# A change to a kernel

A Trainium2 kernel in raw Bass. Each change is traced through the code before it is run; then its result is given, and at the end why.

## The inputs

From the reference program:

~~~python
kernel_name = 'mk_flamingo_gated_d1_seqx_r8_2be15c'
~~~

The reference program's inputs, by name, type and shape:

~~~text
x: float32 [8, 128, 128]
ctx_1024: float32 [8, 128, 128]
g_xattn: float32 [1]
g_ffn: float32 [1]
L0_xattn_Wq: float32 [128, 128]
L0_xattn_bq: float32 [128]
L0_xattn_Wkv: float32 [128, 256]
L0_xattn_bkv: float32 [256]
L0_xattn_Wout: float32 [128, 128]
L0_xattn_bout: float32 [128]
L0_ffn_Wg: float32 [8, 128]
L0_ffn_W1: float32 [8, 512, 128]
L0_ffn_b1: float32 [8, 512]
L0_ffn_Wo: float32 [128, 256]
L0_ffn_bo: float32 [128]
~~~

## The kernel

This version passes the check below. Parts that the changes do not touch are left out, as marked.

~~~python
import concourse.bass as bass
from concourse import mybir
from contextlib import ExitStack
def flamingo_gated_block(nc, x, ctx_in, g_xattn, g_ffn, Wq, bq, Wkv, bkv, Wout, bout, Wg, W1, b1, Wo, bo, out):
    fp32, fp32r, u32 = mybir.dt.float32, mybir.dt.float32r, mybir.dt.uint32
    ALU, ACT, AX = mybir.AluOpType, mybir.ActivationFunctionType, mybir.AxisListType
    T, P, D = x.shape
    NH = 16
    HD = D // NH
    NG = 4
    HG = NH // NG
    GP = P // NG
    SCALE = float(HD) ** -0.5
    NE, H2, _ = W1.shape
    NC = H2 // P
    HH = H2 // 2
    PH = HH // NC
    LN_EPS, TOP_EPS = 1e-5, 1e-9
    T0 = 2
    RB = 4
    PAIRS = NE // 2
    es = ExitStack()
    with es:
        def sb(name, shape, dt=fp32):
            return es.enter_context(nc.sbuf_tensor(name, shape, dt))
        def sem(name):
            return es.enter_context(nc.semaphore(name))
        xs = sb("xs", [P, T, D])
        cs = sb("cs", [P, T, D])
        wq = sb("wq", [D, D])
        wkv = sb("wkv", [D, 2 * D])
# ... lines 32 to 40 left out
        gates = sb("gates", [P, 2])
        ident = sb("ident", [P, P])
        head_mask = sb("head_mask", [P, HG])
        row_mask = sb("row_mask", [P, HG])
# ... lines 45 to 49 left out
        tanh_g = sb("tanh_g", [P, 2])
        wqk = sb("wqk", [D, 2, D])
        wv = sb("wv", [D, D])
        wout_t = sb("wout_t", [D, D])
        wo_t = sb("wo_t", [D, HH])
# ... lines 55 to 60 left out
        rstd = sb("rstd", [P, T])
        xn = sb("xn", [P, 3, D])
        xcT = sb("xcT", [D, 2, 2 * P])
        qk_hi = sb("qk_hi", [D, 3, 2, P], fp32r)
        qk_lo = sb("qk_lo", [D, 3, 2, P], fp32r)
        q_hi_m = sb("q_hi_m", [D, 3, HG, P], fp32r)
        q_lo_m = sb("q_lo_m", [D, 3, HG, P], fp32r)
# ... lines 68 to 103 left out
        w_copy = sb("w_copy", [P, D])
        w1b = sb("w1b", [P, NE, NC])
        w_hi = sb("w_hi", [D, NE, H2], fp32r)
        w_lo = sb("w_lo", [D, NE, H2], fp32r)
        sig = sb("sig", [P, 3, 2, HH])
        gl = sb("gl", [P, NE - 1, HH])
        gacc = sb("gacc", [P, 2, HH])
        gsum = sb("gsum", [P, 2, HH])
        gb = sb("gb", [P, HH])
        bo_share = sb("bo_share", [P, RB, D])
        gT = sb("gT", [P, 2, 2, P])
        y = sb("y", [P, 2, D])
        ps = es.enter_context(nc.psum_tensor("ps", [P, 8, 512], fp32))
        MXB, SCB, PVB, AB, WB, OB = 0, 2, 4, 5, 6, 7
        d_x = [sem(f"d_x{n}") for n in range(2)]
        d_c = [sem(f"d_c{n}") for n in range(2)]
        d_w1 = [sem(f"d_w1_{n}") for n in range(4)]
        d_out = [sem(f"d_out{n}") for n in range(2)]
        d_g, d_wq, d_wkv, d_bqk, d_bv, d_bout, d_wout, d_wo, d_wg, d_bo, d_b1 = [
            sem(n) for n in ("d_g", "d_wq", "d_wkv", "d_bqk", "d_bv", "d_bout", "d_wout", "d_wo", "d_wg", "d_bo",
                             "d_b1")]
        (s_setup, s_AT, s_AP, s_MX, s_mT, s_SC, s_PV, s_OT, s_aT, s_OP, s_XT, s_RT, s_WT, s_FF, s_GT, s_WO) = [
            sem(n) for n in ("s_setup", "s_AT", "s_AP", "s_MX", "s_mT", "s_SC", "s_PV", "s_OT", "s_aT", "s_OP",
                             "s_XT", "s_RT", "s_WT", "s_FF", "s_GT", "s_WO")]
        (a_tanh, a_setup, a_xc, a_hi, a_exp, a_o, a_aT, a_xT, a_lg, a_re, a_wh, a_sum, a_sig, a_gT) = [
            sem(n) for n in ("a_tanh", "a_setup", "a_xc", "a_hi", "a_exp", "a_o", "a_aT", "a_xT", "a_lg", "a_re",
                             "a_wh", "a_sum", "a_sig", "a_gT")]
        (v_chain, v_masks, v_idle, v_wqk, v_bout, v_var, v_xres, v_xn, v_bq, v_v, v_lo, v_max, v_mm, v_at, v_x1, v_var2, v_xn2,
         v_x2, v_route, v_comb, v_b1, v_wo, v_wl, v_woT, v_ones, v_g, v_gb, v_gs, v_y) = [
            sem(n) for n in ("v_chain", "v_masks", "v_idle", "v_wqk", "v_bout", "v_var", "v_xres", "v_xn", "v_bq", "v_v", "v_lo",
                             "v_max", "v_mm", "v_at", "v_x1", "v_var2", "v_xn2", "v_x2", "v_route", "v_comb",
                             "v_b1", "v_wo", "v_wl", "v_woT", "v_ones", "v_g", "v_gb", "v_gs", "v_y")]
        (p_zero, p_ident, p_const, p_iota, p_rstd, p_km, p_qh, p_ql, p_rstd2, p_wa, p_acc, p_res, p_x1) = [
            sem(n) for n in ("p_zero", "p_ident", "p_const", "p_iota", "p_rstd", "p_km", "p_qh", "p_ql", "p_rstd2", "p_wa",
                             "p_acc", "p_res", "p_x1")]
        block = es.enter_context(nc.Block())
        def bc(ap, n):
            return ap.unsqueeze(2).to_broadcast([ap.shape[0], ap.shape[1], n])
        def rep(ap, n):
            return ap.unsqueeze(1).to_broadcast([ap.shape[0], n, ap.shape[1]])
        def logits_bank(t):
            return OB if t < T - 2 else WB
        def on(t):
            return 0 <= t < T
        GROUPS = (0, T0, 2 * T0, T)
        BUSY = (9, 1, 3, 2, 0, 1, 3, 3, 3)
        LAST = T * PAIRS - 1
        LAST_ADDED = 3
        EARLY = 7
        ROUTE = {EARLY: (2,), EARLY + 1: (3,), EARLY + 2: (4, 5), EARLY + 3: (6,), EARLY + 4: (7,), EARLY + 5: (8,),
                 EARLY + 6: (9, 10), EARLY + 7: (11,)}
        ROUTE_STAGES = 12
        steps = range(-2, T + 2)
        @block.sync
        def _(sp):
            xt = x.rearrange("t p d -> p t d")
            w1t = W1.rearrange("e (p c) d -> p e (c d)", c=NC)
            sp.dma_start(xs[:, 0:T0], xt[:, 0:T0]).then_inc(d_x[0], 16)
            sp.dma_start(wq[:, :], Wq).then_inc(d_wq, 16)
            sp.dma_start(bvb[:, :], bkv.partition_broadcast(P)).then_inc(d_bv, 16)
            sp.dma_start(xs[:, T0:T], xt[:, T0:T]).then_inc(d_x[1], 16)
            sp.dma_start(w1[:, 0:2, :], w1t[:, 0:2, :]).then_inc(d_w1[0], 16)
            sp.dma_start(boutb[:, :], bout.partition_broadcast(P)).then_inc(d_bout, 16)
            sp.dma_start(cs[:, T0:T], ctx_in.rearrange("t p d -> p t d")[:, T0:T]).then_inc(d_c[1], 16)
            sp.dma_start(b1s[:, :, :], b1.rearrange("e (p c) -> p e c", c=NC)).then_inc(d_b1, 16)
            sp.dma_start(wout[:, :], Wout).then_inc(d_wout, 16)
            sp.dma_start(bob[:, :], bo.partition_broadcast(P)).then_inc(d_bo, 16)
            sp.dma_start(wo[:, :], Wo).then_inc(d_wo, 16)
            sp.dma_start(wg[:, :], Wg).then_inc(d_wg, 16)
            for n in range(1, 4):
                sp.dma_start(w1[:, 2 * n:2 * n + 2, :], w1t[:, 2 * n:2 * n + 2, :]).then_inc(d_w1[n], 16)
            for t in range(T):
                sp.wait_ge(v_y, t + 1)
                sp.dma_start(out[t], y[:, t % 2, :]).then_inc(d_out[t % 2], 16)
            for n in range(2):
                sp.wait_ge(d_out[n], 16 * (T // 2))
        @block.gpsimd
        def _(pool):
            nc.gpsimd.memset(ident[:, :], 0.0).then_inc(p_zero, 1)
            pool.dma_start(gates[:, 0:1], g_xattn.partition_broadcast(P)).then_inc(d_g, 16)
            pool.dma_start(gates[:, 1:2], g_ffn.partition_broadcast(P)).then_inc(d_g, 16)
            pool.wait_ge(p_zero, 1)
            nc.gpsimd.affine_select(out=ident[:, :], in_=ident[:, :], compare_op=ALU.not_equal, fill=1.0, base=0,
                                    pattern=[[-1, P]], channel_multiplier=1).then_inc(p_ident, 1)
            nc.gpsimd.memset(half_pow[:, :], -0.5).then_inc(p_const, 1)
            def inverse_deviation(n):
                g = slice(GROUPS[n], GROUPS[n + 1])
                pool.wait_ge(v_var, n + 1)
                nc.gpsimd.tensor_tensor(rstd[:, g], var_eps[:, g], half_pow[:, g], ALU.pow).then_inc(p_rstd, 1)
# ... lines 193 to 197 left out
            pool.wait_ge(p_const, 4)
            nc.gpsimd.memset(v_pad[:, :, :, HD:HD + 1], 1.0).then_inc(p_const, 1)
            for e in range(NE):
                nc.gpsimd.memset(iota8[:, e:e + 1], float(e)).then_inc(p_iota, 1)
            def biased_w1(e):
                pool.wait_ge(v_b1, e + 1)
                w = w1[:, e, :].rearrange("p (c d) -> p c d", c=NC)
                nc.gpsimd.tensor_tensor(w, w, bc(w1b[:, e, :], D), ALU.add).then_inc(p_wa, 1)
            def masked(t):
                hm = bc(head_mask[:, :], P)
                if t == 0:
                    pool.wait_ge(v_masks, 1)
                pool.wait_ge(a_hi, 2 * t + 1)
                if t >= 2:
                    pool.wait_ge(s_MX, NG * (t - 1))
                nc.gpsimd.tensor_tensor(k_hi_m[:, t % 2], rep(qk_hi[:, t % 3, 1, :].bitcast(fp32), HG), hm,
                                        ALU.mult).then_inc(p_km, 1)
                if t >= 3:
                    pool.wait_ge(s_SC, NG * (t - 2))
                pool.wait_ge(a_hi, 2 * t + 2)
                nc.gpsimd.tensor_tensor(q_hi_m[:, t % 3], rep(qk_hi[:, t % 3, 0, :].bitcast(fp32), HG), hm,
                                        ALU.mult).then_inc(p_qh, 1)
                pool.wait_ge(v_lo, 2 * t + 1)
                nc.gpsimd.tensor_tensor(q_lo_m[:, t % 3], rep(qk_lo[:, t % 3, 0, :].bitcast(fp32), HG), hm,
                                        ALU.mult).then_inc(p_ql, 1)
                if t == 0:
                    inverse_deviation(1)
            def expert_added(t, e):
                pool.wait_ge(v_g, NE * t + e + 1)
                if e > 1:
                    pool.wait_ge(p_acc, (NE - 3) * t + e - 1)
                nc.gpsimd.tensor_tensor(gacc[:, t % 2, :], gacc[:, t % 2, :], gl[:, e - 1, :],
                                        ALU.add).then_inc(p_acc, 1)
            def bias_residual(b):
                t = RB * b
                pool.wait_ge(v_route, ROUTE_STAGES * (b + 1))
                if b:
                    pool.wait_ge(p_res, 2 * b)
                nc.gpsimd.tensor_tensor(bo_share[:, :, :], rep(bob_t[:, :], RB), bc(scomb[:, t:t + RB], D),
                                        ALU.mult).then_inc(p_res, 1)
                pool.wait_ge(p_res, 2 * b + 1)
                nc.gpsimd.tensor_tensor(x1[:, t:t + RB, :], x1[:, t:t + RB, :], bo_share[:, :, :],
                                        ALU.add).then_inc(p_res, 1)
# ... lines 241 to 248 left out
                    inverse_deviation(2)
                if i == T:
                    bias_residual(0)
                if i == T:
                    for e in range(1, 4):
                        expert_added(0, e)
                if on(i - 1):
                    t = i - 1
                    pool.wait_ge(v_var2, t + 1)
                    nc.gpsimd.tensor_tensor(rstd2[:, t % 2:t % 2 + 1], var2[:, t % 2:t % 2 + 1],
                                            half_pow[:, 0:1], ALU.pow).then_inc(p_rstd2, 1)
            for t in range(T):
                if t == RB:
                    bias_residual(1)
                for e in range(4 if t == 0 else 1, NE - 2 if t < T - 1 else LAST_ADDED + 1):
                    expert_added(t, e)
        @block.scalar
        def _(act):
            ct = ctx_in.rearrange("t p d -> p t d")
            act.dma_start(cs[:, 0:T0], ct[:, 0:T0]).then_inc(d_c[0], 16)
            act.dma_start(wkv[:, :], Wkv).then_inc(d_wkv, 16)
            act.dma_start(bqk[:, 0:1], bq.unsqueeze(1)).then_inc(d_bqk, 16)
            act.dma_start(bqk[:, 1:3], bkv.rearrange("(d two) -> d two", two=2)).then_inc(d_bqk, 16)
            act.wait_ge(d_g, 32)
            nc.scalar.activation(tanh_g[:, :], gates[:, :], ACT.Tanh).then_inc(a_tanh, 1)
            def row_sum(e, c):
                if c == 0:
                    act.wait_ge(d_w1[e // 2], 16)
                if e >= 1 or c >= 1:
                    act.wait_ge(a_sum, NC * e + c)
                nc.scalar.activation(w_copy[:, :], w1[:, e, D * c:D * (c + 1)], ACT.Copy,
                                     accum_out=wsum[:, e, c:c + 1]).then_inc(a_sum, 1)
            def high_parts(t):
                act.wait_ge(s_AP, t + 1)
                if t == 0:
                    act.wait_ge(d_bqk, 32)
                    act.wait_ge(v_bq, 1)
                if t >= 3:
                    act.wait_ge(s_SC, NG * (t - 2))
                    act.wait_ge(p_ql, t - 2)
                    act.wait_ge(v_lo, 2 * (t - 2))
                for k in (1, 0):
                    nc.scalar.activation(qk_hi[:, t % 3, k, :], ps[:, AB, k * P:(k + 1) * P], ACT.Identity,
                                         bias=bqk[:, k:k + 1]).then_inc(a_hi, 1)
            def exp(t, g):
                act.wait_ge(s_SC, NG * t + g + 1)
                if t >= 2:
                    act.wait_ge(s_PV, NG * (t - 2) + g + 1)
                nc.scalar.activation(probs[:, t % 2, g, :], ps[:, SCB + g % 2, :], ACT.Exp).then_inc(a_exp, 1)
            def logits_out(t):
                act.wait_ge(s_RT, t + 1)
                nc.scalar.copy(lg[:, t, :], ps[:, logits_bank(t), 0:NE]).then_inc(a_lg, 1)
            def router_exp(b):
                act.wait_ge(v_route, ROUTE_STAGES * b + 2)
                nc.scalar.activation(pe8[:, :, :], lsub[:, :, :], ACT.Sigmoid if b else ACT.Exp).then_inc(a_re, 1)
            def sigmoid(n):
                if n >= 3:
                    act.wait_ge(v_g, 2 * (n - 2))
                for k, e in enumerate(((0, 2),) if n < LAST else ((0, 1), (1, 2))):
                    act.wait_ge(s_FF, n + 1 + k)
                    b = 2 * (n % 3)
                    nc.scalar.activation(
                        sig[:, n % 3, e[0]:e[1], :].rearrange("p e (c h) -> p e c h", c=NC),
                        ps[:, b + e[0]:b + e[1], :].rearrange("p e (c h) -> p e c h", c=NC)[:, :, :, PH:P],
                        ACT.Sigmoid).then_inc(a_sig, 1)
            def hidden_out(t):
                act.wait_ge(s_GT, t + 1)
                if t >= 2:
                    act.wait_ge(s_WO, t - 1)
                nc.scalar.copy(gT[:, t % 2, :, :], ps[:, 6, 0:2 * P]).then_inc(a_gT, 1)
            for i in steps:
                if on(i + 2):
                    t = i + 2
                    act.wait_ge(s_AT, t + 1)
                    if t >= 2:
                        act.wait_ge(s_AP, t - 1)
                    nc.scalar.copy(xcT[:, t % 2, :], ps[:, AB, 0:2 * P]).then_inc(a_xc, 1)
                if on(i - 1):
                    t = i - 1
                    act.wait_ge(s_PV, NG * (t + 1))
                    if t >= 2:
                        act.wait_ge(s_OT, t - 1)
                    nc.scalar.copy(o_sb[:, t % 2, :, :], ps[:, PVB, :]).then_inc(a_o, 1)
                if 3 <= i < T + 1:
                    logits_out(i - 3)
                if i == T:
                    sigmoid(0)
                if on(i):
                    exp(i, 0)
                    exp(i, 1)
                if i == -1:
                    for c in range(NC):
                        row_sum(0, c)
                if i > -2 and on(i + 2):
                    row_sum(i + 2, 0)
                if on(i + 2):
                    high_parts(i + 2)
                if i > -2 and on(i + 2):
                    row_sum(i + 2, 1)
                if on(i):
                    act.wait_ge(s_WT, i + 1)
                    nc.scalar.copy(w_hi[:, i, :], ps[:, WB, :]).then_inc(a_wh, 1)
                if i == T:
                    sigmoid(1)
                    sigmoid(2)
                if on(i - 1):
                    t = i - 1
                    act.wait_ge(s_aT, t + 1)
                    if t >= 2:
                        act.wait_ge(s_OP, t - 1)
                    nc.scalar.copy(attT[:, t % 2, :], ps[:, OB, 0:P]).then_inc(a_aT, 1)
                if on(i):
                    exp(i, 2)
                if i > -2 and on(i + 2):
                    row_sum(i + 2, 2)
                if i > -2 and on(i + 2):
                    row_sum(i + 2, 3)
                if on(i):
                    exp(i, 3)
                if i == T - 2:
                    router_exp(0)
                if i == T - 1:
                    nc.scalar.activation(table[:, :], tanh_g[:, 0:1], ACT.Sigmoid)
                if i == T:
                    sigmoid(3)
                    sigmoid(4)
                if on(i - 2):
                    t = i - 2
                    act.wait_ge(s_XT, t + 1)
                    if t >= 2:
                        act.wait_ge(s_RT, t - 1)
                        act.wait_ge(v_x2, t - 1)
                    nc.scalar.copy(xn2T[:, t % 2, :], ps[:, OB, 0:P]).then_inc(a_xT, 1)
                if i == T:
                    sigmoid(5)
                if i == T + 1:
                    logits_out(T - 2)
                    sigmoid(6)
                    logits_out(T - 1)
# ... lines 388 to 395 left out
        def _(dve):
            chain = [0]
            def link(ins):
                chain[0] += 1
                ins.then_inc(v_chain, 1)
                dve.wait_ge(v_chain, chain[0])
            def statistics(n):
                tiles = range(GROUPS[n], GROUPS[n + 1])
                dve.wait_ge(d_x[n > 0], 16)
                for t in tiles:
                    last = nc.vector.bn_stats(stats[:, t, :], xs[:, t, :])
                link(last)
                for t in tiles:
                    last = nc.vector.bn_aggr(mv[:, t, :], stats[:, t, :])
                link(last)
                nc.vector.tensor_scalar(var_eps[:, tiles[0]:tiles[-1] + 1], mv[:, tiles[0]:tiles[-1] + 1, 1],
                                        LN_EPS, None, ALU.add).then_inc(v_var, 1)
            nc.vector.memset(idle[:, :], 0.0).then_inc(v_idle, 1)
            statistics(0)
            dve.wait_ge(p_ident, 1)
            nc.vector.tensor_reduce(head_mask[:, :], ident[:, :].rearrange("p (g r d) -> p r g d", g=NG, r=HG),
                                    AX.XY, ALU.add)
            nc.vector.tensor_reduce(row_mask[:, :], ident[:, :].rearrange("p (g c) -> p c g", g=NG)[:, 0:HG, :],
                                    AX.X, ALU.add).then_inc(v_masks, 1)
            link(nc.vector.tensor_reduce(group_mask[:, :], ident[:, :].rearrange("p (g c) -> p g c", g=NG),
                                         AX.X, ALU.add))
            nc.vector.tensor_copy(ones_r[:, :, :], bc(group_mask[:, :], P)).then_inc(v_ones, 1)
            def bias_shares(e):
                dve.wait_ge(a_sum, NC * (e + 1))
                if e == 0:
                    dve.wait_ge(d_b1, 16)
                link(nc.vector.tensor_tensor(w1b[:, e, :], b1s[:, e, :], wsum[:, e, :], ALU.subtract))
                nc.vector.tensor_scalar(w1b[:, e, :], w1b[:, e, :], 1.0 / D, None, ALU.mult).then_inc(v_b1, 1)
            def normalized(t):
                if t in GROUPS:
                    dve.wait_ge(p_rstd, 1 + GROUPS.index(t))
                if t >= 3:
                    dve.wait_ge(s_AT, t - 2)
                nc.vector.tensor_scalar(xn[:, t % 3, :], xs[:, t, :], mv[:, t, 0:1], rstd[:, t:t + 1],
                                        ALU.subtract, ALU.mult).then_inc(v_xn, 1)
            def biased(t):
                dve.wait_ge(a_hi, 2 * (t + 1))
                if t == 0:
                    dve.wait_ge(d_bv, 16)
                    dve.wait_ge(p_const, 5)
                if t >= 3:
                    dve.wait_ge(s_PV, NG * (t - 2))
                nc.vector.tensor_tensor(v_pad[:, t % 3, :, 0:HD],
                                        ps[:, AB, 2 * P:3 * P].rearrange("p (h c) -> p h c", c=HD),
                                        bvb[:, :].rearrange("p (h c two) -> p h c two", c=HD, two=2)[:, :, :, 1],
                                        ALU.add).then_inc(v_v, 1)
                if t >= 3:
                    dve.wait_ge(s_SC, NG * (t - 2))
                    dve.wait_ge(p_ql, t - 2)
                for k in range(2):
                    nc.vector.scalar_tensor_tensor(qk_lo[:, t % 3, k, :], ps[:, AB, k * P:(k + 1) * P],
                                                   bqk[:, k:k + 1], qk_hi[:, t % 3, k, :].bitcast(fp32),
                                                   ALU.add, ALU.subtract).then_inc(v_lo, 1)
            def maxima(t, g):
                dve.wait_ge(s_MX, NG * t + g + 1)
                if g == 0 and t >= 2:
                    dve.wait_ge(s_mT, t - 1)
                if g == 0 and t == 0:
                    dve.wait_ge(p_const, 4)
                nc.vector.tensor_reduce(neg_max[:, t % 2, GP * g:GP * g + HG],
                                        ps[:, MXB + g % 2, :].rearrange("p (r j) -> p r j", r=HG),
                                        AX.X, ALU.max, negate=True).then_inc(v_max, 1)
            def route(b, stages):
                t0 = RB * b
                L = lg[:, t0:t0 + RB, :]
                for k in stages:
                    if k > 0:
                        dve.wait_ge(v_route, ROUTE_STAGES * b + k)
                    if k == 0:
                        dve.wait_ge(a_lg, t0 + RB)
                        last = nc.vector.tensor_reduce(lmax[:, :], L, AX.X, ALU.max)
                    elif k == 1:
                        last = nc.vector.tensor_tensor(lsub[:, :, :], L, bc(lmax[:, :], NE), ALU.subtract)
                    elif k == 2:
                        dve.wait_ge(a_re, b + 1)
                        if b:
                            link(nc.vector.tensor_scalar(lsub[:, :, :], pe8[:, :, :], -1.0, 1.0, ALU.mult, ALU.add))
                            link(nc.vector.reciprocal(lsub[:, :, :], lsub[:, :, :]))
                            link(nc.vector.tensor_tensor(pe8[:, :, :], pe8[:, :, :], lsub[:, :, :], ALU.mult))
                        last = nc.vector.tensor_reduce(psum8[:, :], pe8[:, :, :], AX.X, ALU.add)
                    elif k == 3:
                        last = nc.vector.reciprocal(prec8[:, :], psum8[:, :])
                    elif k == 4:
                        last = nc.vector.tensor_tensor(pr8[:, :, :], pe8[:, :, :], bc(prec8[:, :], NE), ALU.mult)
                    elif k == 5:
                        for n in range(RB):
                            last = nc.vector.max(top8[:, n, :], pr8[:, n, :])
                    elif k == 6:
                        for n in range(RB):
                            nc.vector.max_index(idx8[:, n, :], top8[:, n, :], pr8[:, n, :])
                        last = nc.vector.tensor_tensor(s2[:, :], top8[:, :, 0], top8[:, :, 1], ALU.add)
                    elif k == 7:
                        nc.vector.tensor_copy(idxf[:, :, :], idx8[:, :, 0:2])
# ... lines 494 to 503 left out
                    elif k == 10:
                        nc.vector.tensor_tensor(scomb[:, t0:t0 + RB], w2[:, :, 0], w2[:, :, 1], ALU.add)
                        for n in range(2):
                            last = nc.vector.tensor_tensor(eq8[:, n, :, :], eq8[:, n, :, :], bc(w2[:, :, n], NE),
                                                           ALU.mult)
                    else:
                        last = nc.vector.tensor_tensor(comb[:, t0:t0 + RB, :], eq8[:, 0, :, :], eq8[:, 1, :, :],
                                                       ALU.add)
                    last.then_inc(v_route, 1)
            def gated(n):
# ... lines 514 to 516 left out
                for e in (2 * (n % PAIRS), 2 * (n % PAIRS) + 1):
                    if n < LAST or e < NE - 1:
                        dve.wait_ge(a_sig, n + 1)
                    else:
                        dve.wait_ge(a_sig, n + 2)
                    if e == 0:
                        dst = gacc[:, t % 2, :]
                        if t >= 2:
                            dve.wait_ge(v_gs, t - 1)
                    else:
                        dst = gl[:, e - 1, :]
                        if t >= 1 and e < NE - 2:
                            dve.wait_ge(p_acc, (NE - 3) * (t - 1) + e)
                    h4 = ps[:, 2 * (n % 3) + e % 2, :].rearrange("p (c h) -> p c h", c=NC)
                    nc.vector.scalar_tensor_tensor(
                        dst.rearrange("p (c h) -> p c h", c=NC), h4[:, :, 0:PH], comb[:, t, e:e + 1],
                        sig[:, n % 3, e % 2, :].rearrange("p (c h) -> p c h", c=NC),
                        ALU.mult, ALU.mult).then_inc(v_g, 1)
                    if n == LAST and e == NE - 2:
                        dve.wait_ge(p_acc, (NE - 3) * t + LAST_ADDED)
                        dve.wait_ge(v_gb, T)
                        nc.vector.tensor_tensor(gb[:, :], gb[:, :], gacc[:, t % 2, :], ALU.add).then_inc(v_gb, 1)
                if n == LAST - 1 or (n < LAST and n % PAIRS == PAIRS - 1):
                    dve.wait_ge(v_g, 2 * (n + 1))
                    nc.vector.tensor_tensor(gb[:, :], gl[:, e - 2, :], gl[:, e - 1, :], ALU.add).then_inc(v_gb, 1)
            def experts_sum(t):
                if t >= 2:
                    dve.wait_ge(s_GT, t - 1)
                if t < T - 1:
                    dve.wait_ge(v_gb, t + 1)
                    dve.wait_ge(p_acc, (NE - 3) * (t + 1))
                    nc.vector.tensor_tensor(gsum[:, t % 2, :], gb[:, :], gacc[:, t % 2, :], ALU.add).then_inc(v_gs, 1)
                else:
                    dve.wait_ge(v_gb, T + 1)
                    link(nc.vector.tensor_tensor(gb[:, :], gb[:, :], gl[:, NE - 3, :], ALU.add))
                    dve.wait_ge(v_g, NE * T)
                    nc.vector.tensor_tensor(gsum[:, t % 2, :], gb[:, :], gl[:, NE - 2, :], ALU.add).then_inc(v_gs, 1)
            def result(t):
                if t % RB == 0:
                    dve.wait_ge(p_res, 2 * (t // RB + 1))
                dve.wait_ge(s_WO, t + 1)
                if t >= 2:
                    dve.wait_ge(d_out[t % 2], 16 * (t // 2))
                nc.vector.tensor_tensor(y[:, t % 2, :], ps[:, 7, 0:D], x1[:, t, :], ALU.add).then_inc(v_y, 1)
            normalized(0)
            normalized(1)
            dve.wait_ge(d_wq, 16)
            nc.vector.tensor_scalar(wqk[:, 0, :], wq[:, :], SCALE, None, ALU.mult)
            dve.wait_ge(d_wkv, 16)
            kv = wkv[:, :].rearrange("p (d two) -> p two d", two=2)
            nc.vector.tensor_copy(wqk[:, 1, :], kv[:, 0, :])
            nc.vector.tensor_copy(wv[:, :], kv[:, 1, :]).then_inc(v_wqk, 1)
            dve.wait_ge(d_bqk, 32)
            nc.vector.tensor_scalar(bqk[:, 0:1], bqk[:, 0:1], SCALE, None, ALU.mult).then_inc(v_bq, 1)
            dve.wait_ge(v_bq, 1)
            for i in steps:
# ... lines 573 to 581 left out
                if on(i - 1):
# ... lines 583 to 585 left out
                    if t >= 2:
                        dve.wait_ge(s_aT, t - 1)
                    link(nc.vector.reciprocal(rden[:, :], o[:, :, HD]))
                    nc.vector.tensor_tensor(att[:, t % 2, :].rearrange("p (h c) -> p h c", c=HD), o[:, :, 0:HD],
                                            bc(rden[:, :], HD), ALU.mult).then_inc(v_at, 1)
                if i == T - 2:
                    route(0, range(0, 2))
                if i == T - 1:
                    route(0, range(2, 8))
                if i == T:
                    gated(1)
                    gated(2)
                if on(i + 1) and i >= 0:
                    maxima(i + 1, 2)
                if on(i + 2) and i != -1:
                    biased(i + 2)
                if i == -1:
# ... lines 603 to 645 left out
                if i == -1:
# ... lines 647 to 651 left out
                    statistics(2)
                if on(i + 4) and i >= 0:
                    normalized(i + 4)
                if i == T:
# ... lines 656 to 658 left out
                    dve.wait_ge(p_rstd2, t + 1)
                    if t >= 2:
                        dve.wait_ge(s_XT, t - 1)
                    nc.vector.tensor_scalar(xn2[:, t % 2, :], x1[:, t, :], mv2[:, t % 2, 0:1],
                                            rstd2[:, t % 2:t % 2 + 1], ALU.subtract, ALU.mult).then_inc(v_xn2, 1)
                if on(i - 2):
                    t = i - 2
                    dve.wait_ge(a_xT, t + 1)
                    link(nc.vector.tensor_scalar(x_hi[:, t, :], xn2T[:, t % 2, :], 1.0, None, ALU.add))
                    nc.vector.scalar_tensor_tensor(x_lo[:, t, :], xn2T[:, t % 2, :], 1.0,
                                                   x_hi[:, t, :].bitcast(fp32), ALU.add,
                                                   ALU.subtract).then_inc(v_x2, 1)
                if i == T - 1:
                    gated(0)
                if i == T:
                    gated(4)
                    experts_sum(0)
                    gated(5)
                if i == T + 1:
                    gated(6)
                    route(1, range(0, 2))
            for n in range(EARLY, T * PAIRS):
                gated(n)
                if n in ROUTE:
                    route(1, ROUTE[n])
                if n % PAIRS == 0:
                    experts_sum(n // PAIRS - 1)
                if n == EARLY + 1:
                    result(0)
                elif n % PAIRS == PAIRS - 1 and EARLY < n < LAST:
                    result(n // PAIRS - 1)
            experts_sum(T - 1)
            result(T - 2)
            result(T - 1)
        @block.tensor
        def _(pe):
            mm = nc.tensor.matmul
            def project(t):
                pe.wait_ge(a_xc, t + 1)
                if t == 0:
                    pe.wait_ge(v_wqk, 1)
                xT, cT = xcT[:, t % 2, 0:P], xcT[:, t % 2, P:2 * P]
                mm(ps[:, AB, 0:P], wqk[:, 0, :], xT, start=True, stop=True)
                mm(ps[:, AB, P:2 * P], wqk[:, 1, :], cT, start=True, stop=True)
                mm(ps[:, AB, 2 * P:3 * P], cT, wv[:, :], start=True, stop=True).then_inc(s_AP, 1)
                if t < 2:
                    keep_busy(BUSY[2 + 2 * t])
            def max_scores(t, g):
                n = NG * t + g
                if g == 0:
                    pe.wait_ge(p_km, t + 1)
                    if t == 0:
                        pe.wait_ge(v_ones, 1)
                if n >= 2:
                    pe.wait_ge(v_max, n - 1)
                r = slice(GP * g, GP * (g + 1))
                mm(ps[:, MXB + g % 2, :], qk_hi[r, t % 3, 0, :], k_hi_m[r, t % 2, :, :], start=True,
                   stop=True).then_inc(s_MX, 1)
            def scores(t, g):
                n = NG * t + g
                if n >= 2:
                    pe.wait_ge(a_exp, n - 1)
                if g == 0:
                    pe.wait_ge(p_ql, t + 1)
                    pe.wait_ge(v_lo, 2 * (t + 1))
                r = slice(GP * g, GP * (g + 1))
                o = ps[:, SCB + g % 2, :]
                mm(o, qk_hi[r, t % 3, 1, :], q_hi_m[r, t % 3, :, :], start=True, stop=False)
                mm(o, qk_hi[r, t % 3, 1, :], q_lo_m[r, t % 3, :, :], start=False, stop=False)
                mm(o, qk_lo[r, t % 3, 1, :], q_hi_m[r, t % 3, :, :], start=False, stop=False)
                if g == 0:
                    pe.wait_ge(v_mm, t + 1)
                mm(o, ones_r[:, g, :], max_m[:, t % 2, :, :], start=False, stop=True).then_inc(s_SC, 1)
            def weighted(t, g):
                pe.wait_ge(a_exp, NG * t + g + 1)
                if g == 0 and t >= 1:
                    pe.wait_ge(a_o, t)
                for r in range(HG):
                    last = mm(ps[GP * r:GP * (r + 1), PVB, P * g:P * (g + 1)], v_pad[:, t % 3, HG * g + r, :],
                              probs[:, t % 2, g, P * r:P * (r + 1)], start=True, stop=True)
                last.then_inc(s_PV, 1)
            def logits(t):
                pe.wait_ge(a_xT, t + 1)
                if t >= 1:
                    pe.wait_ge(a_lg, t)
                mm(ps[:, logits_bank(t), 0:NE], xn2T[:, t % 2, :], wgT[:, :], start=True, stop=True).then_inc(s_RT, 1)
            def experts(n):
                t, j = n // PAIRS, n % PAIRS
                if j == 0:
                    pe.wait_ge(v_x2, t + 1)
                if n == 0:
                    pe.wait_ge(v_max, NG * T)
                if n == 1:
                    pe.wait_ge(a_exp, NG * T)
                if n == 2:
                    pe.wait_ge(a_o, T)
                if n >= 3:
                    pe.wait_ge(v_g, 2 * (n - 2))
                if t == 0:
                    pe.wait_ge(v_wl, 2 * j + 2)
                for e in (2 * j, 2 * j + 1):
                    o = ps[:, 2 * (n % 3) + e % 2, :]
                    mm(o, x_hi[:, t, :], w_hi[:, e, :], start=True, stop=False)
                    mm(o, x_hi[:, t, :], w_lo[:, e, :], start=False, stop=False)
                    last = mm(o, x_lo[:, t, :], w_hi[:, e, :], start=False, stop=True)
                    if n == LAST and e % 2 == 0:
                        last.then_inc(s_FF, 1)
                last.then_inc(s_FF, 1)
            def down(t):
                pe.wait_ge(a_gT, t + 1)
                if t >= 1:
                    pe.wait_ge(v_y, t)
                for k in range(2):
                    last = mm(ps[:, 7, 0:D], gT[:, t % 2, k, :], woT[:, k, :], start=(k == 0), stop=(k == 1))
                last.then_inc(s_WO, 1)
            def turn(t):
                pe.wait_ge(v_gs, t + 1)
                if t == 0:
                    pe.wait_ge(a_lg, T)
                else:
                    pe.wait_ge(a_gT, t)
                for k in range(2):
                    last = nc.tensor.transpose(ps[:, 6, P * k:P * (k + 1)], gsum[:, t % 2, P * k:P * (k + 1)],
                                               ident[:, :])
                last.then_inc(s_GT, 1)
            def keep_busy(n):
                for _ in range(n):
                    mm(ps[:, OB, :], idle[:, 0:P], idle[:, :], start=True, stop=True)
            pe.wait_ge(v_idle, 1)
            keep_busy(BUSY[0])
            pe.wait_ge(p_ident, 1)
            for i in steps:
                if on(i + 2):
                    t = i + 2
                    pe.wait_ge(v_xn, t + 1)
                    if t in (0, T0):
                        pe.wait_ge(d_c[t == T0], 16)
                    if t >= 1:
                        pe.wait_ge(v_lo, 2 * t)
                    nc.tensor.transpose(ps[:, AB, 0:P], xn[:, t % 3, :], ident[:, :])
                    nc.tensor.transpose(ps[:, AB, P:2 * P], cs[:, t, :], ident[:, :]).then_inc(s_AT, 1)
                    if t < 2:
                        keep_busy(BUSY[1 + 2 * t])
                if on(i - 1):
                    weighted(i - 1, 3)
                if 3 <= i < T + 1:
                    logits(i - 3)
                if i == T:
                    experts(1)
                if i == -1:
                    project(i + 2)
                if on(i):
                    scores(i, 0)
                if on(i + 1):
                    max_scores(i + 1, 0)
                    max_scores(i + 1, 1)
                if i == -1:
                    keep_busy(BUSY[5])
                if on(i - 1):
                    t = i - 1
                    pe.wait_ge(a_o, t + 1)
                    if t == 0:
                        pe.wait_ge(v_woT, 1)
                    if t >= 2:
                        pe.wait_ge(a_lg, t - 1)
                    for g in range(NG):
                        last = nc.tensor.transpose(ps[:, OB, P * g:P * (g + 1)], o_sb[:, t % 2, g, :], ident[:, :])
                    last.then_inc(s_OT, 1)
                if i == T:
                    experts(2)
                if on(i):
                    scores(i, 1)
                    weighted(i, 0)
                if on(i + 2) and i != -1:
                    project(i + 2)
                if on(i + 1):
                    max_scores(i + 1, 2)
                if on(i):
                    pe.wait_ge(p_wa, i + 1)
                    pe.wait_ge(v_mm, i + 1)
                    for c in range(NC):
                        last = nc.tensor.transpose(ps[:, WB, P * c:P * (c + 1)],
                                                   w1[:, i, D * c:D * (c + 1)], ident[:, :])
                    last.then_inc(s_WT, 1)
                if on(i - 1):
                    t = i - 1
                    pe.wait_ge(v_at, t + 1)
                    nc.tensor.transpose(ps[:, OB, 0:P], att[:, t % 2, :], ident[:, :]).then_inc(s_aT, 1)
                if i == T:
                    experts(3)
# ... lines 849 to 853 left out
                if i == -1:
                    keep_busy(BUSY[6])
                if on(i - 1):
                    t = i - 1
                    pe.wait_ge(a_aT, t + 1)
                    if t == 0:
                        pe.wait_ge(v_xres, 1)
                    mm(ps[:, OB, 0:D], attT[:, t % 2, :], wout_t[:, :], start=True, stop=True).then_inc(s_OP, 1)
                if i == -1:
                    keep_busy(BUSY[7])
                if on(i):
                    scores(i, 3)
# ... lines 866 to 868 left out
                if on(i - 2):
# ... lines 870 to 878 left out
                    pe.wait_ge(v_xn2, t + 1)
                    nc.tensor.transpose(ps[:, OB, 0:P], xn2[:, t % 2, :], ident[:, :]).then_inc(s_XT, 1)
                if on(i + 1):
                    t = i + 1
                    pe.wait_ge(v_max, NG * (t + 1))
                    if t >= 1:
                        pe.wait_ge(v_wl, t)
                    nc.tensor.transpose(ps[:, WB, 0:P], neg_max[:, t % 2, :], ident[:, :]).then_inc(s_mT, 1)
                if i == -1:
                    keep_busy(BUSY[8])
                if i == T:
                    experts(5)
# ... lines 891 to 894 left out
                if i == 0:
                    pe.wait_ge(v_wo, 1)
                    for k in range(2):
                        nc.tensor.transpose(ps[:, OB, k * D:(k + 1) * D], wo_t[:, k * P:(k + 1) * P], ident[:, :])
                    pe.wait_ge(d_wg, 16)
                    nc.tensor.transpose(ps[:, OB, 2 * P:2 * P + NE], wg[:, :], ident[0:NE, 0:NE]).then_inc(s_setup, 1)
            for n in range(EARLY, T * PAIRS):
                experts(n)
                if n == EARLY or n % PAIRS == 2:
                    turn(n // PAIRS - 1)
                if n == EARLY + 1 or (n % PAIRS == 3 and n > EARLY):
                    down(0 if n == EARLY + 1 else n // PAIRS - 1)
            turn(T - 1)
            down(T - 1)
_INS = ["x", "ctx_1024", "g_xattn", "g_ffn", "L0_xattn_Wq", "L0_xattn_bq", "L0_xattn_Wkv", "L0_xattn_bkv",
        "L0_xattn_Wout", "L0_xattn_bout", "L0_ffn_Wg", "L0_ffn_W1", "L0_ffn_b1", "L0_ffn_Wo", "L0_ffn_bo"]
def kernel(**inputs):
# ... lines 912 to 916 left out
    for name in _INS:
        a = np.ascontiguousarray(inputs[name])
        arrays[f"in_{name}"] = a
        args.append(nc.dram_tensor(f"in_{name}", a.shape, mybir.dt.from_np(a.dtype), kind="ExternalInput").ap())
    shape = inputs["x"].shape
    out = nc.dram_tensor("out", shape, mybir.dt.float32, kind="ExternalOutput").ap()
    flamingo_gated_block(nc, *args, out)
    r = run_bass_kernel_spmd(nc, [arrays], core_ids=[0])
    return r.results[0]["out"]
~~~

## The check

Each version is built for the chip and then run in the instruction-level simulator with its race detector on. The run must end, and the outputs must be finite and agree with the reference within bounds. A version can fail by a data race, a semaphore race, a deadlock, NaN or inf, wrong values, a read of memory that it has not written, or a refusal by the build. The simulator fills memory that was never written with NaN and refuses most reads of bytes that still belong to an earlier tile.

## Change 1, to the kernel above

~~~diff
--- before.py
+++ after.py
@@ -143,6 +143,8 @@
             return ap.unsqueeze(1).to_broadcast([ap.shape[0], n, ap.shape[1]])
         def logits_bank(t):
             return OB if t < T - 2 else WB
+        def proj_bank(t):
+            return SCB if t == 1 else AB
         def on(t):
             return 0 <= t < T
         GROUPS = (0, T0, 2 * T0, T)
@@ -288,7 +290,7 @@
                     act.wait_ge(p_ql, t - 2)
                     act.wait_ge(v_lo, 2 * (t - 2))
                 for k in (1, 0):
-                    nc.scalar.activation(qk_hi[:, t % 3, k, :], ps[:, AB, k * P:(k + 1) * P], ACT.Identity,
+                    nc.scalar.activation(qk_hi[:, t % 3, k, :], ps[:, proj_bank(t), k * P:(k + 1) * P], ACT.Identity,
                                          bias=bqk[:, k:k + 1]).then_inc(a_hi, 1)
             def exp(t, g):
                 act.wait_ge(s_SC, NG * t + g + 1)
@@ -317,12 +319,12 @@
                     act.wait_ge(s_WO, t - 1)
                 nc.scalar.copy(gT[:, t % 2, :, :], ps[:, 6, 0:2 * P]).then_inc(a_gT, 1)
             for i in steps:
-                if on(i + 2):
-                    t = i + 2
-                    act.wait_ge(s_AT, t + 1)
-                    if t >= 2:
-                        act.wait_ge(s_AP, t - 1)
-                    nc.scalar.copy(xcT[:, t % 2, :], ps[:, AB, 0:2 * P]).then_inc(a_xc, 1)
+                for t in ((0, 1) if i == -2 else () if i == -1 else (i + 2,)):
+                    if on(t):
+                        act.wait_ge(s_AT, t + 1)
+                        if t >= 2:
+                            act.wait_ge(s_AP, t - 1)
+                        nc.scalar.copy(xcT[:, t % 2, :], ps[:, proj_bank(t), 0:2 * P]).then_inc(a_xc, 1)
                 if on(i - 1):
                     t = i - 1
                     act.wait_ge(s_PV, NG * (t + 1))
@@ -336,13 +338,14 @@
                 if on(i):
                     exp(i, 0)
                     exp(i, 1)
-                if i == -1:
-                    for c in range(NC):
-                        row_sum(0, c)
-                if i > -2 and on(i + 2):
+                if i >= 0 and on(i + 2):
                     row_sum(i + 2, 0)
                 if on(i + 2):
                     high_parts(i + 2)
+                if i == -1:
+                    for c in range(NC):
+                        row_sum(0, c)
+                    row_sum(1, 0)
                 if i > -2 and on(i + 2):
                     row_sum(i + 2, 1)
                 if on(i):
@@ -441,14 +444,14 @@
                 if t >= 3:
                     dve.wait_ge(s_PV, NG * (t - 2))
                 nc.vector.tensor_tensor(v_pad[:, t % 3, :, 0:HD],
-                                        ps[:, AB, 2 * P:3 * P].rearrange("p (h c) -> p h c", c=HD),
+                                        ps[:, proj_bank(t), 2 * P:3 * P].rearrange("p (h c) -> p h c", c=HD),
                                         bvb[:, :].rearrange("p (h c two) -> p h c two", c=HD, two=2)[:, :, :, 1],
                                         ALU.add).then_inc(v_v, 1)
                 if t >= 3:
                     dve.wait_ge(s_SC, NG * (t - 2))
                     dve.wait_ge(p_ql, t - 2)
                 for k in range(2):
-                    nc.vector.scalar_tensor_tensor(qk_lo[:, t % 3, k, :], ps[:, AB, k * P:(k + 1) * P],
+                    nc.vector.scalar_tensor_tensor(qk_lo[:, t % 3, k, :], ps[:, proj_bank(t), k * P:(k + 1) * P],
                                                    bqk[:, k:k + 1], qk_hi[:, t % 3, k, :].bitcast(fp32),
                                                    ALU.add, ALU.subtract).then_inc(v_lo, 1)
             def maxima(t, g):
@@ -698,14 +701,15 @@
                 if t == 0:
                     pe.wait_ge(v_wqk, 1)
                 xT, cT = xcT[:, t % 2, 0:P], xcT[:, t % 2, P:2 * P]
-                mm(ps[:, AB, 0:P], wqk[:, 0, :], xT, start=True, stop=True)
-                mm(ps[:, AB, P:2 * P], wqk[:, 1, :], cT, start=True, stop=True)
-                mm(ps[:, AB, 2 * P:3 * P], cT, wv[:, :], start=True, stop=True).then_inc(s_AP, 1)
+                mm(ps[:, proj_bank(t), 0:P], wqk[:, 0, :], xT, start=True, stop=True)
+                mm(ps[:, proj_bank(t), P:2 * P], wqk[:, 1, :], cT, start=True, stop=True)
+                mm(ps[:, proj_bank(t), 2 * P:3 * P], cT, wv[:, :], start=True, stop=True).then_inc(s_AP, 1)
                 if t < 2:
                     keep_busy(BUSY[2 + 2 * t])
             def max_scores(t, g):
                 n = NG * t + g
                 if g == 0:
+                    pe.wait_ge(a_hi, 2 * (t + 1))
                     pe.wait_ge(p_km, t + 1)
                     if t == 0:
                         pe.wait_ge(v_ones, 1)
@@ -788,17 +792,18 @@
             keep_busy(BUSY[0])
             pe.wait_ge(p_ident, 1)
             for i in steps:
-                if on(i + 2):
-                    t = i + 2
-                    pe.wait_ge(v_xn, t + 1)
-                    if t in (0, T0):
-                        pe.wait_ge(d_c[t == T0], 16)
-                    if t >= 1:
-                        pe.wait_ge(v_lo, 2 * t)
-                    nc.tensor.transpose(ps[:, AB, 0:P], xn[:, t % 3, :], ident[:, :])
-                    nc.tensor.transpose(ps[:, AB, P:2 * P], cs[:, t, :], ident[:, :]).then_inc(s_AT, 1)
-                    if t < 2:
-                        keep_busy(BUSY[1 + 2 * t])
+                for t in ((0, 1) if i == -2 else () if i == -1 else (i + 2,)):
+                    if on(t):
+                        pe.wait_ge(v_xn, t + 1)
+                        if t in (0, T0):
+                            pe.wait_ge(d_c[t == T0], 16)
+                        if t >= 2:
+                            pe.wait_ge(v_lo, 2 * t)
+                        nc.tensor.transpose(ps[:, proj_bank(t), 0:P], xn[:, t % 3, :], ident[:, :])
+                        nc.tensor.transpose(ps[:, proj_bank(t), P:2 * P], cs[:, t, :],
+                                            ident[:, :]).then_inc(s_AT, 1)
+                if i < 0:
+                    keep_busy(BUSY[1 if i == -2 else 3])
                 if on(i - 1):
                     weighted(i - 1, 3)
                 if 3 <= i < T + 1:
~~~

### Trace

1. The diff, hunk by hunk.
 - New `proj_bank(t)`: bank 2 (`SCB`) for t = 1, bank 5 (`AB`) otherwise.
 - `high_parts` reads `ps[:, proj_bank(t), ...]`; touches qk_hi and a_hi.
 - The ACT copy into xcT runs for t = 0 and 1 at i = -2, for none at i = -1, then for i+2; touches s_AT, s_AP, a_xc.
 - ACT row sums: at i = -1, `high_parts(1)` now precedes `row_sum(0, 0..3)` and `row_sum(1, 0)`; touches a_sum, w_copy, wsum.
 - `biased` reads its three column ranges from `proj_bank(t)`; touches v_v, v_lo.
 - `project` writes `proj_bank(t)`.
 - `max_scores` gains `pe.wait_ge(a_hi, 2 * (t + 1))` at g == 0.
 - PE transposes run for t = 0 and 1 at i = -2; the v_lo wait starts at t >= 2; `keep_busy` moves out.

2. New name. `proj_bank` is defined in the kernel body before the engine closures, and SCB = 2 and AB = 5 are bound earlier still. The operands keep their shapes: 384 fp32 columns take 1536 bytes, inside one 2 KiB bank. PE writes, ACT reads and DVE reads of PSUM are legal; each DVE instruction still has one PSUM tensor input.

3. PE at i = -2. It waits v_xn 1 and d_c[0] 16 and transposes tile 0 into bank 5 (s_AT = 1); it then waits v_xn 2 and transposes xn slot 1 and `cs[:, 1]` into bank 2 (s_AT = 2). Is tile 1's data there? `normalized(0)` and `normalized(1)` both run on DVE before its step loop, and the first ctx DMA loads `cs[:, 0:T0]` with T0 = 2, so d_c[0] covers both tiles. `keep_busy(9)` and `keep_busy(1)` write bank 7. Then `project(0)` waits a_xc 1 and v_wqk 1.

4. Could that hang? ACT at i = -2 waits s_AT 1, copies bank 5 (a_xc = 1), waits s_AT 2, copies bank 2 (a_xc = 2), then `high_parts(0)` waits s_AP 1. PE needs only v_xn, d_c and p_ident before s_AT 2, and `normalized(1)` comes ahead of the DVE waits on weights. No cycle forms.

5. Bank 5 for tile 0. `project(0)` overwrites the transposes after a_xc >= 1, so the ACT copy is finished. Meanwhile ACT may still be copying bank 2; the Trainium skill's page on PSUM puts collisions per bank and quadrant, and these are different banks. `high_parts(0)` follows s_AP 1; `biased(0)` waits a_hi 2, so ACT and DVE do not meet in bank 5.

6. Bank 2 for tile 1. At i = -1 PE has no transpose and `project(1)` waits a_xc 2: the copy out of bank 2 has completed. Without the old v_lo 2 wait, `project(1)` may run while DVE still reads tile 0 from bank 5. Is that a conflict? The write goes to bank 2, so no. `high_parts(1)` waits s_AP 2 and fills qk_hi slot 1; tile 0 uses slot 0.

7. Who next writes bank 2? `scores(0, 0)` at i = 0 uses `SCB + 0`. Its own waits before its first write are p_ql 1 and v_lo 2, and n = 0 has no a_exp wait, so on its face it could overwrite tile 1's projection while ACT or DVE still reads it. But at i = 0 PE first takes t = 2: `if t >= 2: pe.wait_ge(v_lo, 2 * t)`, so v_lo >= 4. The fourth v_lo increment comes from `biased(1)`, k = 1, after `dve.wait_ge(a_hi, 2 * (t + 1))` = 4, hence after both ACT reads of bank 2. The v_v read of columns 256:384 is earlier on the strict-FIFO DVE queue. Every tile 1 reader precedes that wait, and the PE stream has the wait before `scores(0, 0)`. The overwrite is ordered.

8. Bank 5 at t = 2: same wait, v_lo 4, past tile 0's last read at v_lo 2. From there `for t in (i + 2,)` gives the old sequence: t = 3 waits v_lo 6, t = T-1 waits 2(T-1). For i >= T-1 the index T-1+2 and up fails `on(t)`.

9. The removed wait. At i = -1 the old v_lo 2 also covered `max_scores(0, g)`, which reads `qk_hi[r, 0, 0, :]`, the second half written (k order is 1, 0). p_km 1 only implies a_hi 1, since `masked` waits `2 * t + 1`. So is q written? The added a_hi 2 covers it at t = 0. At i = 0 it is a_hi 4; at i = T-2 it is 2T, produced by `high_parts(T-1)` in ACT step T-3, whose waits s_SC 4(T-3), p_ql T-3 and v_lo 2(T-3) concern earlier tiles. This neither starves nor leaves a gap. k_hi_m stays behind p_km. At `scores(0, 0)` v_lo 2 is still explicit for qk_lo.

10. Other PE work at i = -1: `max_scores(0, 0..2)` writes banks 0 and 1 with waits v_max n-1; the neg_max transpose into bank 6 waits v_max 4. None of these leaned on bank 5. Lines 849 to 853 are left out; not judged.

11. xcT: slot 0 is rewritten at t = 2 after s_AP 1, slot 1 at t = 3 after s_AP 2. xn: `normalized(3)` waits s_AT 1 before reusing slot 0, which tile 0's transposes have released.

12. Row sums on ACT. New order at i = -1: high_parts(1), then (0,0), (0,1), (0,2), (0,3), (1,0), and then (1,1). The waits `NC * e + c` run 0 (none), 1, 2, 3, 4, 5: each matches the count already issued. d_w1[0] is waited at c == 0. From i = 0, `row_sum(2, 0)` waits 8 after (1,2) and (1,3) at i = -1 gave 8. `bias_shares(0)` waits a_sum 4; its place on DVE is in left-out lines. `high_parts(1)` depends only on s_AP 2, which needs no DVE work after v_wqk, so putting it ahead closes no loop through a_sum.

13. Accumulation flags. In bank 2 each of the three projection matmuls and the first `scores` matmul has start=True; nothing accumulates across tiles, so cleared bits do no harm. `start=False` matmuls in `scores` follow their own start.

14. Weighing. The riskiest new access is tile 1's projection in bank 2, next written by `scores(0, 0)`; `pe.wait_ge(v_lo, 2 * t)` at t = 2 closes it, and the a_hi wait replaces the lost cover for q. No fault appears in the printed lines; the remaining doubt is the left-out lines, chiefly those at i = -1 on DVE. The forecast is that the version will pass.

Verdict before the run: it passes the check (chance of passing: 93 in 100).

### Result

The version passed the check.

## Why change 1 passed

A near version failed with a data race:

~~~text
RaceCondition: Single-core race (core 0)
READ(qk_hi) without proper synchronization with prior op WRITE(qk_hi) which is Activation instruction #9, but this READ is only synchronized with Activation instructions through #8.
Prior Instruction I-340 : ACT Activation out=[dt.float32r@qk_hi_set:[[768, 128], [1, 128]]] in=[dt.float32@ps_set+2560:[[4096, 128], [1, 128]], dt.float32@bqk_set:[[3, 128], [1, 1]], 1, 0] func=ActivationFunctionType.Identity  update:S[a_hi]++1
[cut]
~~~

From that version to this one:

~~~diff
--- before.py
+++ after.py
@@ -710,4 +710,5 @@
                 n = NG * t + g
                 if g == 0:
+                    pe.wait_ge(a_hi, 2 * (t + 1))
                     pe.wait_ge(p_km, t + 1)
                     if t == 0:
~~~

In the passing kernel PE's transposes for tile 1 at i = -1 waited `v_lo` 2. `biased(0)` signals that only after `dve.wait_ge(a_hi, 2 * (t + 1))`, so the wait also ordered `max_scores(0, g)` after both ACT writes of `qk_hi`. The change moves those transposes to i = -2 and starts the wait at `t >= 2`.

What remains, `pe.wait_ge(p_km, t + 1)`, is too weak: `masked` waits `a_hi` 2t + 1 before its k multiply, and `high_parts` writes `for k in (1, 0)`, so the q half `qk_hi[r, t % 3, 0, :]` that the matmul reads is the second write. The added `pe.wait_ge(a_hi, 2 * (t + 1))` orders it.

The near version lacks only that line. Its message has a read of `qk_hi` synchronized through Activation #8 while #9 wrote it. I-340 writes at the start of `qk_hi_set` from `ps_set+2560` (bank 5), which fits tile 0's q half; the reader is not printed and is likely `max_scores(0, 0)`. The rule is the message's: a read needs proper synchronization with the last write.

Bank 2 is the other place: `scores(0, 0)` overwrites tile 1's projection, but only after PE's `v_lo` 4 at t = 2, which follows every ACT and DVE read of it.

On a chip. No chip run of this version is shown, and a pass in the simulator leaves that open.

The trace in hindsight. Step 9 decided it: `p_km` 1 implies only `a_hi` 1, the q half comes second, and the added wait for 2 covers it; the near version's race shows this gap. Step 7 closed the bank 2 reuse through `v_lo` 4.

Step 10 is right that "the neg_max transpose into bank 6 waits v_max 4": the code writes `ps[:, WB, 0:P]` and WB = 6. Its "waits v_max n-1" for `max_scores(0, 0..2)` is incomplete, since it omits the `a_hi` 2, `p_km` and `v_ones` waits at g = 0. Step 4 is false where it says "PE needs only v_xn, d_c and p_ident": `pe.wait_ge(v_idle, 1)` comes first too, but DVE's opening memset meets it, so no cycle forms. Step 6's "At i = -1 PE has no transpose" holds only for the tile transposes, since the neg_max transpose of step 10 runs at i = -1.

Step 10 left lines 849 to 853 unjudged and step 12 the place of `bias_shares(0)`; the pass settles both for the simulator.

To carry over. When a transpose is moved ahead and its semaphore wait goes with it, list the later reads on that queue the wait also covered, and check whether their remaining waits count the last write of the bytes read, here the second of two `qk_hi` halves.
